# A change to a kernel

A Trainium2 kernel in raw Bass. Each change is traced through the code before it is run; then its result is given, and at the end why.

## The inputs

From the reference program:

~~~python
kernel_name = 'mk_seq_preln_d1_jaxref_r8_99ad74'
_drawn_inputs = setup_inputs
def setup_inputs(seed: int=0):
    np.random.seed(seed)
    _w = jnp.asarray
    def _L0_attn_setup():
        import jax, jax.numpy as jnp
        import numpy as np
        import math
        HIDDEN = 512
        NUM_HEADS = 32
        HEAD_DIM = HIDDEN // NUM_HEADS
        SCALE = 1.0 / HEAD_DIM
        def _alibi_slopes(n_heads: int) -> np.ndarray:
            cp2 = 2 ** math.floor(math.log2(n_heads))
            base = 2 ** (-2 ** (-(math.log2(cp2) - 3)))
            slopes = base ** np.arange(1, cp2 + 1, dtype=np.float32)
            if cp2 != n_heads:
                extra_base = 2 ** (-2 ** (-(math.log2(2 * cp2) - 3)))
                n_rem = min(cp2, n_heads - cp2)
                extra = extra_base ** np.arange(1, 1 + 2 * n_rem, 2, dtype=np.float32)
                slopes = np.concatenate([slopes, extra])
            return slopes.astype(np.float32)
        key = jax.random.key(seed)
        k1, k2, k3, k4, k5 = jax.random.split(key, 5)
        B, S = (2, 256)
        return {'hidden_states': jax.random.normal(k1, (B, S, HIDDEN), dtype=jnp.float32), 'w_attn': jax.random.normal(k2, (HIDDEN, 3 * HIDDEN), dtype=jnp.float32) * 0.02, 'b_attn': jnp.zeros((3 * HIDDEN,), dtype=jnp.float32), 'w_proj': jax.random.normal(k3, (HIDDEN, HIDDEN), dtype=jnp.float32) * 0.02, 'b_proj': jnp.zeros((HIDDEN,), dtype=jnp.float32)}
    _L0_attn_in = _L0_attn_setup()
    def _L0_ffn_setup():
        import jax, jax.numpy as jnp
        import numpy as np
        HIDDEN = 512
        INTER = 1376
        key = jax.random.key(seed)
        k0, k1, k2, k3 = jax.random.split(key, 4)
        scale_h = 1.0 / np.sqrt(HIDDEN)
        scale_i = 1.0 / np.sqrt(INTER)
        return {'x': jax.random.normal(k0, (4, 32, HIDDEN), dtype=jnp.float32), 'w_gate': jax.random.normal(k1, (INTER, HIDDEN), dtype=jnp.float32) * scale_h, 'w_up': jax.random.normal(k2, (INTER, HIDDEN), dtype=jnp.float32) * scale_h, 'w_down': jax.random.normal(k3, (HIDDEN, INTER), dtype=jnp.float32) * scale_i}
    _L0_ffn_in = _L0_ffn_setup()
    _d = {'L0_attn_hidden_states': _L0_attn_in['hidden_states'], 'L0_attn_w_attn': _L0_attn_in['w_attn'], 'L0_attn_b_attn': _L0_attn_in['b_attn'], 'L0_attn_w_proj': _L0_attn_in['w_proj'], 'L0_attn_b_proj': _L0_attn_in['b_proj'], 'L0_ffn_w_gate': _L0_ffn_in['w_gate'], 'L0_ffn_w_up': _L0_ffn_in['w_up'], 'L0_ffn_w_down': _L0_ffn_in['w_down']}
    _x0 = _d['L0_attn_hidden_states']
    _d['L0_attn_hidden_states'] = jax.random.normal(jax.random.fold_in(jax.random.key(seed), 1), (4, 512, 512), dtype=_x0.dtype)
    del _x0
    return _d
def setup_inputs(seed=0):
    import zlib
    import numpy as np
    out = dict(_drawn_inputs(seed))
    spreads = {'L0_attn_b_attn': (0.0, 0.1), 'L0_attn_b_proj': (0.0, 0.1)}
    factors = {}
    for name, (base, spread) in spreads.items():
        noise = np.random.default_rng([zlib.crc32(name.encode()), seed]).standard_normal(out[name].shape)
        drawn = base * np.exp(spread * noise) if base else spread * noise
        out[name] = jnp.asarray(drawn.astype(out[name].dtype))
    for name, factor in factors.items():
        out[name] = (out[name] * factor).astype(out[name].dtype)
    return out
~~~

## The kernel

This version passes the check below. Parts that the changes do not touch are left out, as marked.

~~~python
from contextlib import ExitStack
import numpy as np
import concourse.bass as bass
from concourse import mybir
F32 = mybir.dt.float32
F32R = mybir.dt.float32r
BF16 = mybir.dt.bfloat16
ACT = mybir.ActivationFunctionType
ALU = mybir.AluOpType
AX = mybir.AxisListType
P = 128
B, S, D = 4, 512, 512
H, HD = 32, 16
F = 1376
KT = D // P
TT = S // P
HG = P // HD
G = H // HG
NQ = H // 4
QG = NQ // G
SLOTS = 4
# ... lines 22 to 29 left out
K_EXP = ROW_X + 5
WIDE = (512, 512, 256)
COL0 = (0, 512, 1024)
# ... lines 33 to 45 stand in the diff
    return sum(kind in BY_ACT for kind, _ in TILES[:n + 1])
def dve_reads(n):
    return sum(kind in BY_DVE for kind, _ in TILES[:n + 1])
def before_in_bank(n):
# ... lines 50 to 56 stand in the diff
def bf16_part(x):
    return (x.view(np.uint32) & np.uint32(0xFFFF0000)).view(np.float32)
def extra_rows():
    s, parts = slopes() * np.float32(HD), []
# ... lines 61 to 65 left out
    one = np.ones(S, np.float32)
    return np.concatenate(parts), np.stack([pos, one, pos, one, pos])
def rounds(b, per, k=0):
    return (b + 1) * per + k
# ... lines 70 to 82 stand in the diff
        last = dve.tensor_scalar(dst[:, t, :], src[:, t, :], mv[:, t, 0:1], rstd[:, t:t + 1], ALU.subtract, ALU.mult)
    return last
def inverse_deviation(pool, apart, mv, rstd, minus_half, moments_ready, var_ready, rstd_ready, count):
    wait_apart(pool, apart, moments_ready, count)
    pool.tensor_scalar(mv[:, :, 1], mv[:, :, 1], EPS, None, ALU.add).then_inc(var_ready, 1)
    pool.wait_ge(var_ready, count)
    pool.tensor_tensor(rstd[:, :], mv[:, :, 1], minus_half[:, :], ALU.pow).then_inc(rstd_ready, 1)
def kernel_body(nc, x_d, wqkv_d, bqkv_d, wproj_d, bproj_d, wgu_d, wd_d, qx_d, kx_d, out_d):
    with ExitStack() as whole:
        bank = [whole.enter_context(nc.psum_tensor(f"bank{i}", [P, 512], F32)) for i in range(8)]
        ident = whole.enter_context(nc.sbuf_tensor("ident", [P, P], F32))
        minus_half = whole.enter_context(nc.sbuf_tensor("minus_half", [P, TT], F32))
        x1_dram = nc.dram_tensor("x1_dram", [B, TT, P, D], F32, kind="Internal").ap()
        attention(nc, x_d, wqkv_d, bqkv_d, wproj_d, bproj_d, qx_d, kx_d, x1_dram, bank, ident, minus_half)
        ffn(nc, x1_dram, wgu_d, wd_d, out_d, bank, ident, minus_half)
def attention(nc, x_d, wqkv_d, bqkv_d, wproj_d, bproj_d, qx_d, kx_d, x1_dram, bank, ident, minus_half):
    x_v = x_d.rearrange("b (t p) d -> b t p d", p=P)
    stack_dram = nc.dram_tensor("stack_dram", [2, G, TERMS, P, S], BF16, kind="Internal").ap()
    slopes_dram = nc.dram_tensor("slopes_dram", [3, H, S], BF16, kind="Internal").ap()
    pv_dram = nc.dram_tensor("pv_dram", [G, QG * P, S], F32, kind="Internal").ap()
    with ExitStack() as ctx:
        def sb(name, shape, dt=F32):
            return ctx.enter_context(nc.sbuf_tensor(name, shape, dt))
        def sem(name):
            return ctx.enter_context(nc.semaphore(name))
        wqkv_hi = sb("wqkv_hi", [P, KT, 3 * D], F32R)
        wqkv_lo = sb("wqkv_lo", [P, KT, 3 * D], F32R)
        wproj_hi = sb("wproj_hi", [P, KT, D], F32R)
        wproj_lo = sb("wproj_lo", [P, KT, D], F32R)
        bias_qkv = sb("bias_qkv", [P, 3 * G])
        bproj = sb("bproj", [P, D])
# ... lines 114 to 116 left out
        xt = sb("xt", [P, TT, D])
        stats = sb("stats", [P, TT, 6])
        mv = sb("mv", [P, TT, 2])
# ... lines 120 to 125 stand in the diff
        k_st = sb("k_st", [P, SLOTS, 4, S], BF16)
        pt = sb("pt", [P, PT_RING, NBLK * P])
        v_nat = sb("v_nat", [P, TT, H, 2 * HD])
        bm = sb("bm", [P, 4, NBLK])
        mx = sb("mx", [P, 4, TT])
# ... lines 131 to 144 stand in the diff
        zeroed = sem("zeroed")
        masks_made = sem("masks_made")
        w_hi_done = sem("w_hi_done")
        w_split = sem("w_split")
        w_split_v = sem("w_split_v")
        setup_done = sem("setup_done")
        slopes_cast = sem("slopes_cast")
        slopes_stored = sem("slopes_stored")
        x_in = [sem(f"x_in{t}") for t in range(TT)]
        apart = {e: sem(f"apart_{e}") for e in ("sp", "pool", "dve", "pe")}
        step_done = sem("step_done")
        moments_ready = sem("moments_ready")
        var_ready = sem("var_ready")
        rstd_ready = sem("rstd_ready")
        normed = sem("normed")
        tile_done = sem("tile_done")
        act_read = sem("act_read")
        dve_read = sem("dve_read")
        p2_done = sem("p2_done")
        p3_done = sem("p3_done")
        parts_stored = [sem("q_stored"), sem("k_stored")]
        stacked = [sem(f"stacked{s}") for s in range(SLOTS)]
        s_done = sem("s_done")
        s_maxed = sem("s_maxed")
        m_ready = sem("m_ready")
        m_placed = [sem(f"m_placed{i}") for i in range(2)]
        t_done = sem("t_done")
        exp_done = sem("exp_done")
# ... lines 173 to 190 stand in the diff
                sp.dma_start(xt[:, t, :], x_v[0, t]).then_inc(x_in[t], 16)
            for k in range(KT):
                sp.dma_start(wqkv_raw[:, k, :], wqkv_d[k * P:(k + 1) * P, :]).then_inc(wqkv_in[k], 16)
            sp.dma_start(qx_raw, qx_d).then_inc(consts_in, 16)
            sp.dma_start(kx_raw, kx_d).then_inc(consts_in, 16)
            with nc.allow_non_contiguous_dma(reason="biases, once, a column per partition"):
                sp.dma_start(bias_qkv[:, :], bqkv_d.rearrange("(c p) -> p c", p=P)).then_inc(consts_in, 16)
            sp.dma_start(bproj[:, :], bproj_d.rearrange("(a d) -> a d", a=1).broadcast_to([P, D])).then_inc(consts_in, 16)
# ... lines 199 to 213 stand in the diff
                    q_parts, k_parts = part[:, 0, :, :], part[:, 1, :, :]
                    sources = ((q_parts[:, 0:3, :], q_parts[:, 0:2, :], q_parts[:, 0:1, :]),
                               [k_parts[:, i:i + 1, :].broadcast_to([P, n, S]) for i, n in enumerate((3, 2, 1))])
                    for c in range(2):
                        sp.wait_ge(p3_done, rounds(b, 2 * G, 2 * g + c + 1))
                        for r, n, src in zip((0, 3, 5), (3, 2, 1), sources[c]):
                            sp.dma_start(stack_dram[c, g, r:r + n].rearrange("r p s -> p r s"), src).then_inc(parts_stored[c], 16)
                def load_stacks(c):
                    g, at, s = c // QG, c % QG * 4, c % SLOTS
                    wait_apart(sp, apart["sp"], t_done, rounds(b, UNITS, QU * (c + 1 - SLOTS)))
                    for i, st in enumerate((q_st, k_st)):
                        sp.wait_ge(parts_stored[i], rounds(b, G * PARTS_INCS, (g + 1) * PARTS_INCS))
                        sp.dma_start(st[0:ROW_X, s, :, :], stack_dram[i, g].rearrange("r (e h) s -> (r e) h s", h=HG)
                                     [:, at:at + 4, :]).then_inc(stacked[s], 16)
                    sp.dma_start(q_st[ROW_X:K_EXP:2, s, :, :], slopes_dram[:, 4 * c:4 * c + 4, :]).then_inc(stacked[s], 16)
                def place_maxima(c):
                    n = 4 * TT
                    sp.wait_ge(dve_read, rounds(b, DVE_READS, dve_reads(TILE_AT["M", c])))
                    for a in range(2):
                        row = ROW_X + 1 + 2 * a
                        sp.dma_start(q_st[row:row + 1, c % SLOTS, :, :].rearrange("p h (t n) -> p (h t) n", n=P),
                                     mt[a * n:(a + 1) * n, c % 2, :]).then_inc(m_placed[c % 2], 16)
                def regroup(c):
                    g, at = c // QG, c % QG * P
# ... lines 238 to 249 stand in the diff
                load_stacks(1)
                store_parts(1)
                load_stacks(2)
                load_stacks(3)
                place_maxima(0)
# ... lines 255 to 278 stand in the diff
        def _(pool):
            for m in (ident, identb, mask_qk, mask_kq):
# ... lines 281 to 283 left out
            for m in (ident, identb):
                pool.affine_select(out=m[:, :], in_=m[:, :], compare_op=ALU.not_equal, fill=1.0, base=0,
                                   pattern=[[-1, P]], channel_multiplier=1).then_inc(masks_made, 1)
# ... lines 287 to 319 stand in the diff
                    act.wait_ge(tile_done, rounds(b, NT, n + 1))
                    return bank[TILE_BANK[n]]
                def first_part(c, g):
                    src = done("QK"[c], g)
# ... lines 324 to 331 stand in the diff
                                       ACT.Exp, scale=1.0 / HD).then_inc(exp_done, 1)
                def copy_pv(c):
                    act.wait_ge(pv_done, rounds(b, NQ, c + 1))
                    act.wait_ge(pv_stored[c % 2], rounds(b, G * 16, c // 2 * 16))
# ... lines 336 to 373 stand in the diff
            def first_step(ins):
                first_steps[0] += 1
                ins.then_inc(w_split_v, 1)
# ... lines 377 to 389 stand in the diff
            first_step(dve.tensor_tensor(wproj_lo[:, :, :], wproj_raw, wproj_hi[:, :, :].bitcast(F32), ALU.subtract))
            dve.memset(v_nat[:, :, :, HD:2 * HD], 1.0).then_inc(setup_done, 1)
            dve.wait_ge(setup_done, 1)
            with dve.Fori(0, B) as b:
                steps = [0]
                def step(ins):
                    steps[0] += 1
                    ins.then_inc(step_done, 1)
                    wait_apart(dve, apart["dve"], step_done, rounds(b, STEPS, steps[0]))
                def done(kind, i):
                    n = TILE_AT[kind, i]
                    dve.wait_ge(tile_done, rounds(b, NT, n + 1))
                    if kind in BY_ACT:
                        dve.wait_ge(act_read, rounds(b, ACT_READS, act_reads(n)))
                    return bank[TILE_BANK[n]]
                def remainder(c, g):
                    src = done("QK"[c], g)
                    dve.wait_ge(p3_done, rounds(b, 2 * G, 2 * g + c - 1))
                    dve.scalar_tensor_tensor(out=rest[:, c, :], in0=src[:, :],
                                             scalar=bias_qkv[:, c * G + g:c * G + g + 1], in1=part[:, c, 0, :],
                                             op0=ALU.add, op1=ALU.subtract).then_inc(dve_read, 1)
                def block_maxima(h):
                    for k in range(3):
                        dve.wait_ge(s_done, rounds(b, UNITS, 3 * h + k + 1))
                        dve.tensor_reduce(bm[:, h % 4, COL0[k] // P:(COL0[k] + WIDE[k]) // P],
                                          bank[k][:, 0:WIDE[k]].rearrange("p (n q) -> p n q", q=P), AX.X,
                                          ALU.max).then_inc(s_maxed, 1)
                def row_maxima(c):
                    dve.wait_ge(s_maxed, rounds(b, UNITS, QU * (c + 1)))
# ... lines 419 to 423 left out
                    step(dve.tensor_scalar(mparts[:, 0, :], flat, -1.0, None, ALU.mult))
                    dve.scalar_tensor_tensor(out=mparts[:, 1, :], in0=flat, scalar=-1.0, in1=mparts[:, 0, :],
                                             op0=ALU.mult, op1=ALU.subtract).then_inc(m_ready, 1)
                def copy_maxima(c):
# ... lines 428 to 453 stand in the diff
                        if c + 2 < NQ:
                            block_maxima(4 * (c + 2) + i)
                        if i == 0 and c + 1 < NQ:
                            copy_maxima(c + 1)
                        if i == 1 and c in (0, 2):
# ... lines 459 to 490 stand in the diff
                    back, m = before_in_bank(n)
# ... lines 492 to 509 stand in the diff
                def values(t):
                    exact_product(pe, free("V", t), [(fT_hi[:, k, t * P:(t + 1) * P], fT_lo[:, k, t * P:(t + 1) * P],
                                                      wqkv_hi[:, k, 2 * D:3 * D], wqkv_lo[:, k, 2 * D:3 * D])
# ... lines 513 to 518 stand in the diff
                    for k, tiles in enumerate(((3,), (2, 0), (1,))):
                        pe.wait_ge(s_maxed, rounds(b, UNITS, 3 * h + k - 2))
                        at = 0
                        for t in tiles:
                            n = (t + 1) * P
                            pe.matmul(bank[k][:, at:at + n], q_st[0:K_MAX, s, h % 4, t * P:(t + 1) * P],
                                      k_st[0:K_MAX, s, h % 4, 0:n], start=True, stop=False)
                            last = pe.matmul(bank[k][:, at + n - P:at + n], identb[:, :], mask_qk[:, :],
                                             start=False, stop=True)
                            at += n
                        last.then_inc(s_done, 1)
# ... lines 530 to 534 left out
                def shifted_scores(h):
# ... lines 536 to 541 left out
                    for k, tiles in enumerate(((0,), (1, 3), (2,))):
                        pe.wait_ge(exp_done, rounds(b, UNITS, 3 * h + k - 2))
                        at = 0
                        for t in tiles:
# ... lines 546 to 548 left out
                            last = pe.matmul(bank[3 + k][:, at:at + P], identb[:, :], mask_kq[:, :],
# ... lines 550 to 552 left out
                def weigh_values(c):
                    pe.wait_ge(exp_done, rounds(b, UNITS, QU * (c + 1)))
                    pe.wait_ge(pv_copied, rounds(b, NQ, c))
                    for t, at in ((0, 0), (1, 4 * P), (2, 8 * P), (3, 7 * P)):
                        n = S - t * P
                        for j in range(4):
                            last = pe.matmul(bank[6][32 * j:32 * j + 32, t * P:S], v_nat[:, t, 4 * c + j, :],
                                             pt[:, (4 * c + j) % PT_RING, at:at + n], start=(t == 0), stop=(t == TT - 1))
                    last.then_inc(pv_done, 1)
# ... lines 562 to 588 stand in the diff
                        if c + 2 < NQ:
                            scores(4 * (c + 2) + i)
                        if i == 0 and c + 1 < NQ:
# ... lines 592 to 594 left out
                        if i == 1 and c in (0, 2):
                            project(0, 2 + c // 2)
# ... lines 597 to 602 stand in the diff
def exact_product(pe, out, operands, start=True, stop=True):
    passes = [p for a_hi, a_lo, b_hi, b_lo in operands for p in ((a_hi, b_hi), (a_hi, b_lo), (a_lo, b_hi))]
    for i, (a, c) in enumerate(passes):
        last = pe.matmul(out[:, :], a, c, start=(start and i == 0), stop=(stop and i == len(passes) - 1))
    return last
def ffn(nc, x1_dram, wgu_d, wd_d, out_d, bank, ident, minus_half):
    out_v = out_d.rearrange("b (t p) d -> b t p d", p=P)
    RAW = 2
    with ExitStack() as ctx:
        def sb(name, shape, dt=F32):
            return ctx.enter_context(nc.sbuf_tensor(name, shape, dt))
        def sem(name):
            return ctx.enter_context(nc.semaphore(name))
# ... lines 616 to 621 left out
        x1 = sb("x1", [P, TT, D])
        hn = sb("hn", [P, TT, D])
        stats = sb("stats2", [P, TT, 6])
        mv = sb("mv2", [P, TT, 2])
        rstd = sb("rstd2", [P, TT])
# ... lines 627 to 636 left out
        step_done = sem("step_done2")
        apart = {e: sem(f"apart2_{e}") for e in ("pool", "dve")}
        moments_ready = sem("moments_ready2")
        var_ready = sem("var_ready2")
        rstd_ready = sem("rstd_ready2")
        normed = sem("normed2")
        t_done = sem("t_done2")
# ... lines 644 to 701 left out
        def _(dve):
            for s, n in ((step_done, FSTEPS), (normed, 1), (lo_done, KT), (gu_done, FT), (gu_lo_done, FT), (out_ready, TT)):
                dve.sem_inc(s, n)
            for f in range(FT):
# ... lines 706 to 709 left out
                dve.tensor_tensor(wd_lo[:, f, :], wd_raw[:, f % RAW, :], wd_hi[:, f, :].bitcast(F32),
                                  ALU.subtract).then_inc(w_lo_done, 1)
            with dve.Fori(0, B) as b:
                steps = [0]
                def step(ins):
                    steps[0] += 1
# ... lines 716 to 722 stand in the diff
                                      ALU.subtract).then_inc(lo_done, 1)
                for f in range(FT):
# ... lines 725 to 727 left out
                    dve.tensor_tensor(gu[:, f % 2, :], bank[5 + 2 * (f % 2)][:, :], silu[:, f % 2, :],
                                      ALU.mult).then_inc(gu_done, 1)
# ... lines 730 to 796 left out
~~~

## The check

Each version is built for the chip and then run in the instruction-level simulator with its race detector on. The run must end, and the outputs must be finite and agree with the reference within bounds. A version can fail by a data race, a semaphore race, a deadlock, NaN or inf, wrong values, a read of memory that it has not written, or a refusal by the build. The simulator fills memory that was never written with NaN and refuses most reads of bytes that still belong to an earlier tile.

## Change 1, to the kernel above

~~~diff
--- before.py
+++ after.py
@@ -33,13 +33,15 @@
 NBLK = sum(WIDE) // P
 PT_RING = 6
 SPREAD = (7, 3, 4, 5)
-TILES = ([("T", k) for k in range(KT)] + [("Q", 0), ("K", 0), ("Q", 1), ("K", 1)] + [("V", t) for t in range(TT)]
+BESIDE = (0, 1, 2, 6)
+TILES = ([("Q", 0), ("K", 0), ("V", 0), ("V", 1), ("V", 2), ("Q", 1), ("K", 1), ("V", 3)]
          + [("M", 0), ("M", 1), ("Q", 2), ("K", 2), ("M", 2), ("M", 3), ("Q", 3), ("K", 3)]
-         + [("M", c) for c in range(4, NQ)] + [("P", t) for t in range(TT)])
+         + [("M", c) for c in range(4, NQ)] + [("T", k) for k in range(KT)] + [("P", t) for t in range(TT)])
 NT = len(TILES)
 TILE_AT = {t: n for n, t in enumerate(TILES)}
-PROLOGUE = TILE_AT["V", TT - 1] + 1
-TILE_BANK = [SPREAD[n % 4] if n < PROLOGUE else SPREAD[i] if kind == "P" else 7 for n, (kind, i) in enumerate(TILES)]
+PROLOGUE = TILE_AT["M", 0]
+TILE_BANK = [SPREAD[n % 4] if n < PROLOGUE else SPREAD[i] if kind == "P" else BESIDE[i] if kind == "T" else 7
+             for n, (kind, i) in enumerate(TILES)]
 BY_ACT = "TQKV"
 BY_DVE = "TQKMP"
 def act_reads(n):
@@ -50,7 +52,7 @@
     earlier = [m for m in range(n) if TILE_BANK[m] == TILE_BANK[n]]
     return (0, earlier[-1]) if earlier else (1, max(m for m in range(NT) if TILE_BANK[m] == TILE_BANK[n]))
 ACT_READS, DVE_READS = act_reads(NT - 1), dve_reads(NT - 1)
-STEPS = 1 + 2 * NQ + G + 3
+STEPS = 2 * NQ + G + 1
 def slopes():
     start = 2.0 ** (-(2.0 ** -(np.log2(H) - 3)))
     return (start ** np.arange(1, H + 1, dtype=np.float32)).astype(np.float32)
@@ -70,13 +72,13 @@
 def wait_apart(eng, apart, semaphore, value):
     eng.wait_ge(semaphore, value)
     eng.sem_inc(apart, 1)
-def layernorm(dve, step, src, dst, stats, mv, rstd, moments_ready, rstd_ready, count):
-    for t in range(TT):
-        last = dve.bn_stats(stats[:, t, :], src[:, t, :])
-    step(last)
+def statistics(dve, src, stats, t):
+    return dve.bn_stats(stats[:, t, :], src[:, t, :])
+def moments(dve, stats, mv, moments_ready):
     for t in range(TT):
         last = dve.bn_aggr(mv[:, t, :], stats[:, t, :])
     last.then_inc(moments_ready, 1)
+def normalise(dve, src, dst, mv, rstd, moments_ready, rstd_ready, count):
     dve.wait_ge(moments_ready, count)
     dve.wait_ge(rstd_ready, count)
     for t in range(TT):
@@ -120,6 +122,8 @@
         rstd = sb("rstd", [P, TT])
         fT_hi = sb("fT_hi", [P, KT, S], F32R)
         fT_lo = sb("fT_lo", [P, KT, S], F32R)
+        aT_hi = sb("aT_hi", [P, G, S], F32R)
+        aT_lo = sb("aT_lo", [P, G, S], F32R)
         part = sb("part", [P, 2, 3, S], BF16)
         rest = sb("rest", [P, 2, S])
         q_st = sb("q_st", [P, SLOTS, 4, S], BF16)
@@ -131,14 +135,15 @@
         mparts = sb("mparts", [P, 2, 4 * TT], BF16)
         mt = sb("mt", [2 * 4 * TT, 2, P], BF16)
         pv_raw = sb("pv_raw", [P, 2, S])
-        attnT = sb("attnT", [P, 2, S])
-        sums = sb("sums", [P, 2, S])
-        xr = sb("xr", [P, 2, D])
-        qx_sb = sb("qx_sb", [3 * H, S], BF16)
+        attnT = sb("attnT", [P, S])
+        sums = sb("sums", [P, S])
+        XR_SLOTS = (2, 3)
+        xr = pt[:, XR_SLOTS[0]:XR_SLOTS[-1] + 1, :].rearrange("p a b -> p (a b)")[:, 0:TT * D].rearrange("p (t d) -> p t d", t=TT)
         wqkv_raw = pt[:, :, :].rearrange("p a b -> p (a b)")[:, 0:KT * 3 * D].rearrange("p (k n) -> p k n", k=KT)
         wproj_raw = v_nat[:, :, :, :].rearrange("p t h e -> p (t h e)")[:, 0:KT * D].rearrange("p (k n) -> p k n", k=KT)
-        qx_raw = attnT[0:3 * H, 0, :]
+        qx_raw = attnT[0:3 * H, :]
         kx_raw = pv_raw[ROW_X:K_EXP, 0, :]
+        qx_sb = part[0:3 * H, 0, 0, :]
         consts_in = sem("consts_in")
         wqkv_in = [sem(f"wqkv_in{k}") for k in range(KT)]
         wproj_in = sem("wproj_in")
@@ -173,18 +178,20 @@
         pv_done = sem("pv_done")
         pv_copied = sem("pv_copied")
         pv_stored = [sem(f"pv_stored{i}") for i in range(2)]
-        attn_in = [sem(f"attn_in{i}") for i in range(2)]
+        attn_in = sem("attn_in")
         attn_ready = sem("attn_ready")
         attn_hi = sem("attn_hi")
         attn_split = sem("attn_split")
-        xr_in = [sem(f"xr_in{s}") for s in range(2)]
+        xr_in = sem("xr_in")
+        xr_biased = sem("xr_biased")
         x1_ready = sem("x1_ready")
-        x1_stored = [sem(f"x1_stored{s}") for s in range(2)]
+        x1_stored = sem("x1_stored")
         block = ctx.enter_context(nc.Block())
         UNITS = 3 * H
         QU = 3 * 4
         STACK_INCS = 3 * 16
         PARTS_INCS = 3 * 16
+        XR_INCS = TT * 16
         @block.sync
         def _(sp):
             for t in range(TT):
@@ -199,15 +206,14 @@
             sp.dma_start(wproj_raw, wproj_d.rearrange("(k p) n -> p k n", p=P)).then_inc(wproj_in, 16)
             for s, n in ([(x, G * PARTS_INCS) for x in parts_stored] + [(x, NQ // 2 * 32) for x in m_placed]
                          + [(x, NQ // SLOTS * STACK_INCS) for x in stacked] + [(x, NQ // 2 * 16) for x in pv_stored]
-                         + [(x, G // 2 * 32) for x in attn_in] + [(x, TT // 2 * 16) for x in xr_in + x1_stored]):
+                         + [(attn_in, G * 32), (xr_in, XR_INCS), (x1_stored, XR_INCS)]):
                 sp.sem_inc(s, n)
             sp.wait_ge(slopes_cast, 1)
-            sp.dma_start(slopes_dram.rearrange("a h s -> (a h) s"), qx_sb[:, :]).then_inc(slopes_stored, 16)
+            sp.dma_start(slopes_dram.rearrange("a h s -> (a h) s"), qx_sb).then_inc(slopes_stored, 16)
             sp.wait_ge(slopes_stored, 16)
-            sp.wait_ge(setup_done, 1)
             with sp.Fori(0, B) as b:
                 def load_next_tokens():
-                    wait_apart(sp, apart["sp"], tile_done, rounds(b, NT, KT))
+                    wait_apart(sp, apart["sp"], tile_done, rounds(b - 1, NT, TILE_AT["T", KT - 1] + 1))
                     for t in range(TT):
                         sp.dma_start(xt[:, t, :], x_v[(b + 1) % B, t]).then_inc(x_in[t], 16)
                 def store_parts(g):
@@ -238,12 +244,12 @@
                     sp.wait_ge(pv_copied, rounds(b, NQ, c + 1))
                     sp.dma_start(pv_dram[g, at:at + P, :], pv_raw[:, c % 2, :]).then_inc(pv_stored[c % 2], 16)
                     if c % QG == QG - 1:
-                        wait_apart(sp, apart["sp"], attn_split, rounds(b, G, g - 1))
+                        wait_apart(sp, apart["sp"], attn_split, rounds(b, G, g))
                         for i in range(2):
                             sp.wait_ge(pv_stored[i], rounds(b, G * 16, (g + 1) * 16))
                         rows = pv_dram[g].rearrange("(h e) s -> h e s", e=2 * HD)
-                        sp.dma_start(attnT[:, g % 2, :], rows[:, 0:HD, :]).then_inc(attn_in[g % 2], 16)
-                        sp.dma_start(sums[:, g % 2, :], rows[:, HD:2 * HD, :]).then_inc(attn_in[g % 2], 16)
+                        sp.dma_start(sums[:, :], rows[:, HD:2 * HD, :]).then_inc(attn_in, 16)
+                        sp.dma_start(attnT[:, :], rows[:, 0:HD, :]).then_inc(attn_in, 16)
                 store_parts(0)
                 load_next_tokens()
                 load_stacks(0)
@@ -255,24 +261,21 @@
                 for c in range(NQ):
                     if c + 1 < NQ:
                         place_maxima(c + 1)
+                    if c in (1, 3):
+                        store_parts(2 + c // 2)
+                    if c >= 1 and c + SLOTS - 1 < NQ:
+                        load_stacks(c + SLOTS - 1)
+                    if c == NQ - 1:
+                        wait_apart(sp, apart["sp"], pv_done, rounds(b, NQ, NQ - 1))
+                        for t in range(TT):
+                            sp.dma_start(xr[:, t, :], x_v[b, t]).then_inc(xr_in, 16)
                     if c >= 1:
                         regroup(c - 1)
-                    if c in (0, 2):
-                        store_parts(2 + c // 2)
-                    if c + SLOTS < NQ:
-                        load_stacks(c + SLOTS)
-                for t in range(2):
-                    wait_apart(sp, apart["sp"], x1_stored[t], rounds(b - 1, 32, 32))
-                    sp.dma_start(xr[:, t, :], x_v[b, t]).then_inc(xr_in[t], 16)
                 regroup(NQ - 1)
                 for t in range(TT):
                     wait_apart(sp, apart["sp"], x1_ready, rounds(b, TT, t + 1))
-                    sp.dma_start(x1_dram[b, t], xr[:, t % 2, :]).then_inc(x1_stored[t % 2], 16)
-                    if t < 2:
-                        wait_apart(sp, apart["sp"], x1_stored[t], rounds(b, 32, 16))
-                        sp.dma_start(xr[:, t, :], x_v[b, t + 2]).then_inc(xr_in[t], 16)
-            for t in range(2):
-                sp.wait_ge(x1_stored[t], rounds(B - 1, 32, 32))
+                    sp.dma_start(x1_dram[b, t], xr[:, t, :]).then_inc(x1_stored, 16)
+            sp.wait_ge(x1_stored, rounds(B - 1, XR_INCS, XR_INCS))
             for t in range(TT):
                 sp.wait_ge(x_in[t], 16 * (B + 1))
         @block.gpsimd
@@ -287,33 +290,39 @@
             for m, sign in ((mask_qk, 1), (mask_kq, -1)):
                 pool.affine_select(out=m[:, :], in_=m[:, :], compare_op=ALU.is_ge, fill=NEG, base=0,
                                    pattern=[[-sign, P]], channel_multiplier=sign).then_inc(masks_made, 1)
-            pool.sem_inc(p2_done, 2 * G)
-            pool.sem_inc(p3_done, 2 * G)
+            for s, n in ((p3_done, 2 * G), (xr_biased, 1)):
+                pool.sem_inc(s, n)
             inverse_deviation(pool, apart["pool"], mv, rstd, minus_half, moments_ready, var_ready, rstd_ready, 1)
             pool.wait_ge(w_hi_done, 1)
             pool.tensor_tensor(wqkv_lo[:, 0, :], wqkv_raw[:, 0, :], wqkv_hi[:, 0, :].bitcast(F32),
                                ALU.subtract).then_inc(w_split, 1)
             with pool.Fori(0, B) as b:
-                for g in range(G):
-                    for c in range(2):
-                        n = 2 * g + c
-                        wait_apart(pool, apart["pool"], dve_read, rounds(b, DVE_READS, dve_reads(TILE_AT["QK"[c], g])))
-                        pool.tensor_copy(part[:, c, 1, :], rest[:, c, :]).then_inc(p2_done, 1)
-                        pool.wait_ge(p2_done, rounds(b, 2 * G, n + 1))
-                        pool.tensor_tensor(part[:, c, 2, :], rest[:, c, :], part[:, c, 1, :], ALU.subtract).then_inc(p3_done, 1)
+                for n in range(2 * G):
+                    c = n % 2
+                    wait_apart(pool, apart["pool"], p2_done, rounds(b, 2 * G, n + 1))
+                    pool.tensor_tensor(part[:, c, 2, :], rest[:, c, :], part[:, c, 1, :], ALU.subtract).then_inc(p3_done, 1)
                 inverse_deviation(pool, apart["pool"], mv, rstd, minus_half, moments_ready, var_ready, rstd_ready, b + 2)
+                wait_apart(pool, apart["pool"], xr_in, rounds(b, XR_INCS, XR_INCS))
+                for t in range(TT):
+                    last = pool.tensor_tensor(xr[:, t, :], xr[:, t, :], bproj[:, :], ALU.add)
+                last.then_inc(xr_biased, 1)
         @block.scalar
         def _(act):
-            act.sem_inc(act_read, ACT_READS)
-            act.sem_inc(exp_done, UNITS)
-            act.sem_inc(pv_copied, NQ)
-            act.sem_inc(attn_hi, G)
+            for s, n in ((act_read, ACT_READS - KT), (exp_done, UNITS), (pv_copied, NQ), (p2_done, 2 * G), (attn_hi, G)):
+                act.sem_inc(s, n)
             for k in range(KT):
                 act.wait_ge(wqkv_in[k], 16)
                 act.copy(wqkv_hi[:, k, :], wqkv_raw[:, k, :]).then_inc(w_hi_done, 1)
+            def transposed_hi(b):
+                for k in range(KT):
+                    n = TILE_AT["T", k]
+                    act.wait_ge(tile_done, rounds(b, NT, n + 1))
+                    act.copy(fT_hi[:, k, :], bank[TILE_BANK[n]][:, :]).then_inc(act_read, 1)
+            transposed_hi(-1)
             act.wait_ge(wproj_in, 16)
             act.copy(wproj_hi[:, :, :], wproj_raw).then_inc(w_hi_done, 1)
             act.wait_ge(consts_in, 64)
+            act.wait_ge(slopes_stored, 16)
             with act.Fori(0, B) as b:
                 def done(kind, i):
                     n = TILE_AT[kind, i]
@@ -324,8 +333,17 @@
                     act.wait_ge(parts_stored[c], rounds(b, G * PARTS_INCS, g * PARTS_INCS))
                     act.activation(part[:, c, 0, :], src[:, :], ACT.Identity,
                                    bias=bias_qkv[:, c * G + g:c * G + g + 1]).then_inc(act_read, 1)
+                def second_part(c, g):
+                    act.wait_ge(dve_read, rounds(b, DVE_READS, dve_reads(TILE_AT["QK"[c], g])))
+                    act.copy(part[:, c, 1, :], rest[:, c, :]).then_inc(p2_done, 1)
+                def copy_values(t):
+                    act.copy(v_nat[:, t, :, 0:HD],
+                             done("V", t)[:, :].rearrange("p (h e) -> p h e", e=HD)).then_inc(act_read, 1)
                 def exponentials(h):
-                    act.wait_ge(pv_done, rounds(b, NQ, (h - PT_RING) // 4 + 1))
+                    if h >= PT_RING:
+                        act.wait_ge(pv_done, rounds(b, NQ, (h - PT_RING) // 4 + 1))
+                    elif h in XR_SLOTS:
+                        act.wait_ge(x1_stored, rounds(b, XR_INCS, 0))
                     for k in range(3):
                         act.wait_ge(t_done, rounds(b, UNITS, 3 * h + k + 1))
                         act.activation(pt[:, h % PT_RING, COL0[k]:COL0[k] + WIDE[k]], bank[3 + k][:, 0:WIDE[k]],
@@ -336,38 +354,47 @@
                     act.copy(pv_raw[:, c % 2, :], bank[6][:, :]).then_inc(pv_copied, 1)
                 def attention_hi(g):
                     if g == 0:
-                        act.wait_ge(tile_done, rounds(b, NT, TILE_AT["K", G - 1] + 1))
+                        act.wait_ge(tile_done, rounds(b, NT, 0))
                     act.wait_ge(attn_ready, rounds(b, G, g + 1))
-                    act.activation(fT_hi[:, g, :], attnT[:, g % 2, :], ACT.Identity,
+                    act.activation(aT_hi[:, g, :], attnT[:, :], ACT.Identity,
                                    bias=bias_qkv[:, 2 * G + g:2 * G + g + 1]).then_inc(attn_hi, 1)
-                for k in range(KT):
-                    act.copy(fT_hi[:, k, :], done("T", k)[:, :]).then_inc(act_read, 1)
-                for g in range(2):
-                    for c in range(2):
-                        first_part(c, g)
+                for c in range(2):
+                    first_part(c, 0)
+                    second_part(c, 0)
                 act.wait_ge(w_split, 1)
                 act.wait_ge(setup_done, 1)
-                for t in range(TT):
-                    act.copy(v_nat[:, t, :, 0:HD],
-                             done("V", t)[:, :].rearrange("p (h e) -> p h e", e=HD)).then_inc(act_read, 1)
+                for t in range(3):
+                    copy_values(t)
+                for c in range(2):
+                    first_part(c, 1)
+                    second_part(c, 1)
+                copy_values(3)
                 for c in range(NQ):
+                    projected = 2 + c // 2 if c in (0, 2) else None
                     exponentials(4 * c)
+                    if c in (1, 3):
+                        second_part(1, 2 + c // 2)
                     exponentials(4 * c + 1)
-                    if c in (0, 2):
-                        first_part(0, 2 + c // 2)
+                    if projected:
+                        first_part(0, projected)
                     exponentials(4 * c + 2)
+                    if projected:
+                        second_part(0, projected)
                     if c >= 1:
                         copy_pv(c - 1)
+                    if c == 5:
+                        attention_hi(0)
                     exponentials(4 * c + 3)
-                    if c in (0, 2):
-                        first_part(1, 2 + c // 2)
-                    if c % 2 == 1 and c >= 3:
-                        attention_hi((c - 3) // 2)
+                    if projected:
+                        first_part(1, projected)
+                    if c >= NQ - 2:
+                        attention_hi(c - 5)
                 copy_pv(NQ - 1)
+                transposed_hi(b)
                 attention_hi(G - 1)
         @block.vector
         def _(dve):
-            for s, n in ((step_done, STEPS), (dve_read, DVE_READS), (s_maxed, UNITS), (m_ready, NQ),
+            for s, n in ((step_done, STEPS), (dve_read, DVE_READS - KT - TT), (s_maxed, UNITS), (m_ready, NQ),
                          (attn_ready, G), (attn_split, G), (x1_ready, TT)):
                 dve.sem_inc(s, n)
             first_steps = [0]
@@ -377,13 +404,25 @@
                 dve.wait_ge(w_split_v, first_steps[0])
             for t in range(TT):
                 dve.wait_ge(x_in[t], 16)
-            layernorm(dve, first_step, xt, xt, stats, mv, rstd, moments_ready, rstd_ready, 1).then_inc(normed, 1)
+                last = statistics(dve, xt, stats, t)
+            first_step(last)
+            moments(dve, stats, mv, moments_ready)
+            normalise(dve, xt, xt, mv, rstd, moments_ready, rstd_ready, 1).then_inc(normed, 1)
             for k in range(1, KT):
                 dve.wait_ge(w_hi_done, k + 1)
                 first_step(dve.tensor_tensor(wqkv_lo[:, k, :], wqkv_raw[:, k, :], wqkv_hi[:, k, :].bitcast(F32), ALU.subtract))
             assert first_steps[0] == qkv_split_count()
+            def transposed_lo(b):
+                for k in range(KT):
+                    n = TILE_AT["T", k]
+                    dve.wait_ge(act_read, rounds(b, ACT_READS, act_reads(n)))
+                    dve.tensor_tensor(fT_lo[:, k, :], bank[TILE_BANK[n]][:, :], fT_hi[:, k, :].bitcast(F32),
+                                      ALU.subtract).then_inc(dve_read, 1)
+            transposed_lo(-1)
+            dve.wait_ge(dve_read, DVE_READS - TT)
+            dve.sem_inc(dve_read, TT)
             dve.wait_ge(consts_in, 64)
-            dve.tensor_copy(qx_sb[:, :], qx_raw).then_inc(slopes_cast, 1)
+            dve.tensor_copy(qx_sb, qx_raw).then_inc(slopes_cast, 1)
             for s in range(SLOTS):
                 dve.tensor_copy(k_st[ROW_X:K_EXP, s, :, :], kx_raw.rearrange("p (a s) -> p a s", a=1).broadcast_to([K_EXP - ROW_X, 4, S]))
             dve.wait_ge(w_hi_done, KT + 1)
@@ -428,26 +467,37 @@
                     src = done("M", c)
                     dve.wait_ge(m_placed[c % 2], rounds(b, NQ // 2 * 32, c // 2 * 32))
                     dve.tensor_copy(mt[:, c % 2, :], src[0:2 * 4 * TT, 0:P // 2].bitcast(BF16)).then_inc(dve_read, 1)
-                def finish_group(g):
-                    dve.wait_ge(attn_in[g % 2], rounds(b, G // 2 * 32, (g // 2 + 1) * 32))
-                    step(dve.reciprocal(sums[:, g % 2, :], sums[:, g % 2, :]))
-                    dve.tensor_tensor(attnT[:, g % 2, :], attnT[:, g % 2, :], sums[:, g % 2, :], ALU.mult).then_inc(attn_ready, 1)
+                def invert_sums(g, q):
+                    dve.wait_ge(attn_in, rounds(b, G * 32, (g + 1) * 32))
+                    return dve.reciprocal(sums[:, q * P:(q + 1) * P], sums[:, q * P:(q + 1) * P])
+                def divide(g):
+                    dve.tensor_tensor(attnT[:, :], attnT[:, :], sums[:, :], ALU.mult).then_inc(attn_ready, 1)
+                def attention_lo(g):
+                    if g == 0:
+                        dve.wait_ge(tile_done, rounds(b, NT, 0))
                     dve.wait_ge(attn_hi, rounds(b, G, g + 1))
-                    dve.scalar_tensor_tensor(out=fT_lo[:, g, :], in0=attnT[:, g % 2, :],
-                                             scalar=bias_qkv[:, 2 * G + g:2 * G + g + 1], in1=fT_hi[:, g, :].bitcast(F32),
+                    dve.scalar_tensor_tensor(out=aT_lo[:, g, :], in0=attnT[:, :],
+                                             scalar=bias_qkv[:, 2 * G + g:2 * G + g + 1], in1=aT_hi[:, g, :].bitcast(F32),
                                              op0=ALU.add, op1=ALU.subtract).then_inc(attn_split, 1)
-                for k in range(KT):
-                    dve.tensor_tensor(fT_lo[:, k, :], done("T", k)[:, :], fT_hi[:, k, :].bitcast(F32),
-                                      ALU.subtract).then_inc(dve_read, 1)
-                for g in range(2):
-                    for c in range(2):
-                        remainder(c, g)
-                for h in range(4):
-                    block_maxima(h)
+                def attention_of(g):
+                    for q in range(4):
+                        last = invert_sums(g, q)
+                    step(last)
+                    divide(g)
+                remainder(0, 0)
+                remainder(1, 0)
+                block_maxima(0)
+                remainder(0, 1)
+                block_maxima(1)
+                block_maxima(2)
+                remainder(1, 1)
+                block_maxima(3)
                 row_maxima(0)
+                block_maxima(4)
+                block_maxima(5)
                 copy_maxima(0)
-                for h in range(4, 8):
-                    block_maxima(h)
+                block_maxima(6)
+                block_maxima(7)
                 row_maxima(1)
                 for c in range(NQ):
                     for i in range(4):
@@ -459,32 +509,52 @@
                             remainder(0, 2 + c // 2)
                         if i == 3 and c in (0, 2):
                             remainder(1, 2 + c // 2)
+                        if c == 4:
+                            last = invert_sums(0, i)
+                        if i == 2 and c in (1, 2, 3, 5):
+                            t = min(c - 1, 3)
+                            dve.wait_ge(x_in[t], (b + 2) * 16)
+                            stats_made = statistics(dve, xt, stats, t)
+                    if c == 4:
+                        step(last)
+                        divide(0)
                     if c + 2 < NQ:
                         row_maxima(c + 2)
-                    if c % 2 == 1 and c >= 3:
-                        finish_group((c - 3) // 2)
+                    if c == 5:
+                        attention_lo(0)
+                        step(stats_made)
+                        moments(dve, stats, mv, moments_ready)
                     if c == NQ - 2:
-                        for t in range(TT):
-                            dve.wait_ge(x_in[t], (b + 2) * 16)
-                        layernorm(dve, step, xt, xt, stats, mv, rstd, moments_ready, rstd_ready, b + 2).then_inc(normed, 1)
-                for t in range(2):
-                    dve.wait_ge(xr_in[t], rounds(b, 32, 16))
-                    last = dve.tensor_tensor(xr[:, t, :], xr[:, t, :], bproj[:, :], ALU.add)
-                step(last)
-                finish_group(G - 1)
+                        attention_of(1)
+                        normalise(dve, xt, xt, mv, rstd, moments_ready, rstd_ready, b + 2).then_inc(normed, 1)
+                        attention_lo(1)
+                    if c == NQ - 1:
+                        attention_of(2)
+                        attention_lo(2)
+                transposed_lo(b)
+                attention_of(3)
+                attention_lo(3)
+                dve.wait_ge(xr_biased, rounds(b, 1, 1))
                 for t in range(TT):
-                    if t >= 2:
-                        dve.wait_ge(xr_in[t % 2], rounds(b, 32, 32))
-                        step(dve.tensor_tensor(xr[:, t % 2, :], xr[:, t % 2, :], bproj[:, :], ALU.add))
-                    dve.tensor_tensor(xr[:, t % 2, :], done("P", t)[:, :], xr[:, t % 2, :], ALU.add).then_inc(dve_read, 1)
+                    dve.tensor_tensor(xr[:, t, :], done("P", t)[:, :], xr[:, t, :], ALU.add).then_inc(dve_read, 1)
                     dve.wait_ge(dve_read, rounds(b, DVE_READS, dve_reads(TILE_AT["P", t])))
                     dve.sem_inc(x1_ready, 1)
                 assert steps[0] == STEPS, (steps[0], STEPS)
         @block.tensor
         def _(pe):
-            for s, n in ((tile_done, NT), (s_done, UNITS), (t_done, UNITS), (pv_done, NQ)):
+            for s, n in ((tile_done, TILE_AT["T", 0]), (s_done, UNITS), (t_done, UNITS), (pv_done, NQ)):
                 pe.sem_inc(s, n)
             pe.wait_ge(masks_made, 4)
+            def transpose_tokens(b):
+                pe.wait_ge(normed, b + 2)
+                for k in range(KT):
+                    n = TILE_AT["T", k]
+                    for t in range(TT):
+                        last = pe.transpose(bank[TILE_BANK[n]][:, t * P:(t + 1) * P], xt[:, t, k * P:(k + 1) * P], ident[:, :])
+                    last.then_inc(tile_done, 1)
+            transpose_tokens(-1)
+            pe.wait_ge(tile_done, NT - TT)
+            pe.sem_inc(tile_done, TT)
             with pe.Fori(0, B) as b:
                 def free(kind, i):
                     n = TILE_AT[kind, i]
@@ -492,18 +562,11 @@
                     pe.wait_ge(act_read, rounds(b - back, ACT_READS, act_reads(m)))
                     pe.wait_ge(dve_read, rounds(b - back, DVE_READS, dve_reads(m)))
                     return bank[TILE_BANK[n]]
-                def transpose_tokens():
-                    pe.wait_ge(normed, b + 1)
-                    for k in range(KT):
-                        out = free("T", k)
-                        for t in range(TT):
-                            last = pe.transpose(out[:, t * P:(t + 1) * P], xt[:, t, k * P:(k + 1) * P], ident[:, :])
-                        last.then_inc(tile_done, 1)
                 def project(c, g):
                     if (c, g) == (0, 0):
                         pe.wait_ge(w_split, 1)
                         pe.wait_ge(w_split_v, qkv_split_count())
-                        pe.wait_ge(dve_read, rounds(b, DVE_READS, KT))
+                        pe.wait_ge(dve_read, rounds(b - 1, DVE_READS, dve_reads(TILE_AT["T", KT - 1])))
                     at = c * D + g * P
                     exact_product(pe, free("QK"[c], g), [(wqkv_hi[:, k, at:at + P], wqkv_lo[:, k, at:at + P],
                                                           fT_hi[:, k, :], fT_lo[:, k, :]) for k in range(KT)]).then_inc(tile_done, 1)
@@ -513,6 +576,8 @@
                                                      for k in range(KT)]).then_inc(tile_done, 1)
                 def scores(h):
                     c, s = h // 4, h // 4 % SLOTS
+                    if h == 0:
+                        pe.wait_ge(setup_done, 1)
                     if h % 4 == 0:
                         n = NQ // SLOTS * STACK_INCS
                         pe.wait_ge(stacked[s], rounds(b, n, (c // SLOTS + 1) * STACK_INCS))
@@ -562,27 +627,32 @@
                 def project_out():
                     outs = [free("P", t) for t in range(TT)]
                     for k in range(G):
-                        if k >= G - 2:
-                            pe.wait_ge(attn_split, rounds(b, G, k + 1))
+                        if k == 0:
+                            pe.wait_ge(w_split_v, qkv_split_count() + 1)
+                        pe.wait_ge(attn_split, rounds(b, G, k + 1))
                         for t in range(TT):
                             rows = slice(t * P, (t + 1) * P)
-                            last = exact_product(pe, outs[t], [(fT_hi[:, k, rows], fT_lo[:, k, rows], wproj_hi[:, k, :],
+                            last = exact_product(pe, outs[t], [(aT_hi[:, k, rows], aT_lo[:, k, rows], wproj_hi[:, k, :],
                                                                 wproj_lo[:, k, :])], start=(k == 0), stop=(k == G - 1))
                             if k == G - 1:
                                 last.then_inc(tile_done, 1)
-                transpose_tokens()
-                for g in range(2):
-                    project(0, g)
-                    project(1, g)
+                project(0, 0)
+                project(1, 0)
                 values(0)
                 values(1)
-                for h in range(4):
-                    scores(h)
                 values(2)
+                scores(0)
+                project(0, 1)
+                scores(1)
+                scores(2)
+                project(1, 1)
+                scores(3)
+                scores(4)
                 values(3)
+                scores(5)
                 transpose_maxima(0)
-                for h in range(4, 8):
-                    scores(h)
+                scores(6)
+                scores(7)
                 for c in range(NQ):
                     for i in range(4):
                         shifted_scores(4 * c + i)
@@ -597,6 +667,9 @@
                         if i == 3 and c in (0, 2):
                             project(1, 2 + c // 2)
                 weigh_values(NQ - 1)
+                pe.wait_ge(s_maxed, rounds(b, UNITS, UNITS))
+                pe.wait_ge(pv_copied, rounds(b, NQ, NQ))
+                transpose_tokens(b)
                 project_out()
 def qkv_split_count():
     return 1 + KT - 1
@@ -716,7 +789,11 @@
                     ins.then_inc(step_done, 1)
                     wait_apart(dve, apart["dve"], step_done, rounds(b, FSTEPS, steps[0]))
                 dve.wait_ge(x1_in, (b + 1) * 16 * TT)
-                layernorm(dve, step, x1, hn, stats, mv, rstd, moments_ready, rstd_ready, b + 1).then_inc(normed, 1)
+                for t in range(TT):
+                    last = statistics(dve, x1, stats, t)
+                step(last)
+                moments(dve, stats, mv, moments_ready)
+                normalise(dve, x1, hn, mv, rstd, moments_ready, rstd_ready, b + 1).then_inc(normed, 1)
                 for k in range(KT):
                     dve.wait_ge(hi_done, rounds(b, KT, k + 1))
                     dve.tensor_tensor(hT_lo[:, k, :], bank[4 + k][:, :], hT_hi[:, k, :].bitcast(F32),
~~~

### Trace

**Step 1, inventory in diff order.**
- Tables: T moves from the front of `TILES` to after M7. `BESIDE=(0,1,2,6)`, `PROLOGUE=TILE_AT["M",0]`, `STEPS=2*NQ+G+1`.
- `layernorm` becomes `statistics`, `moments` and `normalise`.
- Buffers: new `aT_hi`/`aT_lo`. `attnT` and `sums` become single. `xr` is a view of `pt` slots 2 and 3. `qx_sb` is a view of `part`.
- Semaphores: single `attn_in`, `xr_in`, `x1_stored`; new `xr_biased`.
- SP: no `setup_done` wait; `load_next_tokens` waits on round b-1; stacks, parts, regroup and xr loads reordered.
- Pool: only third parts, plus the bias add.
- ACT: `transposed_hi`, `second_part`, `copy_values`, new order.
- DVE: `transposed_lo`, split statistics, new attention calls.
- PE: `transpose_tokens(-1)` ahead, `transpose_tokens(b)` at the end, new prologue; `project_out` reads `aT`.
- ffn: same layernorm, spelled out.

**Step 2, tile table.** Indices: Q0 0, K0 1, V0 2, V1 3, V2 4, Q1 5, K1 6, V3 7, M0 8, M1 9, Q2 10, K2 11, M2 12, M3 13, Q3 14, K3 15, M4..M7 16..19, T 20..23, P 24..27. NT=28, ACT_READS=16, DVE_READS=24. Prologue banks are 7,3,4,5,7,3,4,5. The program orders of PE, ACT and DVE each follow this list, K2 and K3 included (`i == 3`), so the counting waits name the right reads.

**Step 3, starting counts.** `tile_done` starts at 20. Four transposes give 24, then `pe.wait_ge(tile_done, NT - TT)` and +4 give 28 = rounds(0,28,0). `act_read` is 12+4=16. `dve_read` is 24-4-4=16, +4 =20, +4 =24. `transposed_lo(-1)` at n=20 waits for act_read 13, which is the first copy. `normed` reaches 1 before the loop and `transpose_tokens(-1)` wants 1. `qkv_split_count()` is 4: one statistics step and three splits. `STEPS`: 16 from `row_maxima` (two per call by the old formula), 4 attention groups, 1 statistics = 21. All agree.

**Step 4, do T tiles collide in banks 0, 1, 2, 6?** They bypass `free`. At the end of a round PE waits for `s_maxed` UNITS and `pv_copied` NQ, which clears all four banks. Next round, `project(0, 0)` waits for dve_read of T3 at round b-1, and each DVE read follows its ACT read through `act_read`. PE stands behind that before `scores(0)` and `weigh_values(0)`. Both sides are closed.

**Step 5, banks 3, 4, 5, 7.** P1 to P3 find Q1, K1, V3 as predecessors, though shifted scores used those banks later. `weigh_values(NQ - 1)` waits for every `exp_done`, so they are free. P0 follows M7. In the next round K0, V0, V1 wait for dve counts 22, 23, 24 of the previous round, the P reads. M0 in bank 7 waits for V2: act 5. The opening lines of `shifted_scores` are left out; independently, maxima of c=0 are placed only after DVE passed `remainder(1, 1)`, though that does not order V3's ACT read. What those lines wait on is not guessed.

**Step 6, prologue ordering.** DVE: remainders (0,0), (1,0), maxima 0, (0,1), maxima 1, 2, (1,1), maxima 3, row 0, 4, 5, copy M0, 6, 7. PE's score h needs maxima h-1. Q1 comes after score 0, K1 after score 2, and score 2 needs maxima 1, which needs Q1: available. Score 4 needs maxima 3, after K1: available. M0 follows score 5, before which maxima 4 was done, and DVE asks for M0 after maxima 5. No cycle. ACT's `second_part(0,0)` waits only for tile Q0's remainder.

**Step 7, parts.** Could `second_part` overwrite a slice being stored? ACT's earlier `first_part` waited for `parts_stored[c]` at g*48. `rest` is rewritten only after p3_done 2g+c-1, and Pool's subtraction follows p2. ACT issues (0,g),(1,g) in Pool's n order; (1,2) and (1,3) come at c=1 and c=3, where SP stores them. `load_stacks(4)` follows `store_parts(2)` at c=1, in time for `scores(16)` at c=2. `load_stacks(6)` follows `store_parts(3)` at c=3, for scores 24 at c=4.

**Step 8, single attnT: does SP block itself?** At c=4, `regroup(3)` stores pv 3, then waits for attn_split 1, given by DVE at the end of c=5. Before that point c=5 needs place 5 and stack 7, both issued before the regroup. M6's copy needs places 0, 2, 4, issued. ACT's `copy_pv(4)` needs stores 0 and 2. `attention_hi(0)` stands at ACT c=5, after `divide(0)` at DVE c=4, whose load comes from SP c=2. At c=6, `place_maxima(7)` precedes `regroup(5)`, which waits for split 2; `copy_pv(5)` needs stores 1 and 3, done. After the loop, `copy_pv(7)` needs store 5. Progress holds to group 3, loaded after split 3.

**Step 9, attnT and aT lifetimes.** `attn_split` comes after `attention_lo`, which waited for `attn_hi`; hence both readers are finished before SP reloads. `aT` is rewritten after `rounds(b, NT, 0)`, when P3 of the last round is complete. Each wait on `attn_in` asks for the whole 32 of the group, as the Trainium skill (DMA: Bandwidth & Descriptors) requires of DMA counts.

**Step 10, xr inside pt.** Two slots hold 2560 elements, 2048 used. Their last heads are 26 and 27 (26%6=2, 27%6=3), read by `weigh_values(6)`; SP waits for pv_done 7. Heads 28..31 use slots 4,5,0,1. In the next round heads 2 and 3 wait for all 64 of `x1_stored`. Heads 0,1,4,5 no longer wait, yet ACT passed `copy_pv(7)`, hence pv_done 8. Pool reads `bproj` without a `consts_in` wait, but `xr_in` descends from pv_done, from exponentials, from ACT's `consts_in` wait. `xr_biased` is 1 then b+2.

**Step 11, aliases and the removed wait.** `qx_sb` covers 96 partitions of `part`; ACT waits for `slopes_stored` before `first_part`. `load_stacks` writes `k_st[0:ROW_X]`, DVE writes rows from ROW_X; PE now waits for `setup_done` at h=0. ACT's `setup_done` wait still guards `v_nat`, `pt` and `pv_raw`.

**Step 12, tokens.** `load_next_tokens` waits for b*28+24, T3 of the previous transposition. Statistics at c=1,2,3,5 cover t=0,1,2,3; `step(stats_made)` precedes `moments`; normalise at c=6 raises `normed` to b+2. fT is rewritten after T tiles, behind every projection on PE.

**Step 13, space.** Bytes per partition: weights 65536, biases 2096, three bf16 masks (inferred from unseen lines) 768, xt 8192, small statistics 144, fT 16384, aT 16384, part 6144, rest 4096, stacks 32768, pt 30720, v_nat 16384, bm/mx/mparts/mt 800, pv_raw 4096, attnT and sums 4096, ident and minus_half 528. The sum is 209136, against about 208 KiB (the Trainium skill, SBUF — State Buffer). About 3.8 KB remain.

**Step 14, weighing.** No fault was found in printed lines. The riskiest new access is xr in `pt` slots 2 and 3, closed by the `pv_done` NQ-1 wait before loading and `act.wait_ge(x1_stored, rounds(b, XR_INCS, 0))` afterwards. The unseen guard in `shifted_scores` and the narrow space margin remain. The forecast is a pass.

Verdict before the run: it passes the check (chance of passing: 83 in 100).

### Result

The version failed with a data race.

~~~text
RaceCondition: Single-core race (core 0)
READ(mx) without proper synchronization with prior op WRITE(mx) which is DVE instruction #189, but this READ is only synchronized with DVE instructions through #188.
Prior Instruction I-1836 : DVE TensorReduce wait:S[s_maxed]>=R[DVE_tmp_1831] out=[dt.float32@mx_set+3:[[16, 128], [4, 4]]] in=[dt.float32@bm_set:[[40, 128], [10, 4], [1, 4]]] op=AluOpType.max axis=AxisListType.X 
Current Instruction I-1844 : DVE TensorScalarPtr out=[dt.bfloat16@mparts_set:[[32, 128], [1, 16]]] in=[dt.float32@mx_set:[[16, 128], [1, 16]], -1] op0=AluOpType.mult reverse0=False op1=AluOpType.bypass reverse1=False apply_transpose=False is_tensor_scalar_addr=False is_scalar_tensor_tensor=False is_tensor_tensor_scan=False negate_second_output=False  update:S[step_done]++1
~~~

## Trying a fix

The message names a DVE `TensorReduce` (#189) writing `mx+3` and the `tensor_scalar` that reads `mx` in `row_maxima`; that read is ordered only through #188. The reduces stand in left-out lines, but the two steps per call in `STEPS` make it likely that a `step` follows them. `step` attaches its increment to the instruction it is given. At c=5 the change makes `stats_made` at `i == 2`, but calls `step(stats_made)` only after `row_maxima(7)`. In the queue, that increment fires before the reduces, so the first count awaited in `row_maxima(7)` can be reached without them. Only the `s_maxed` wait then orders anything, likely through #188, the last block maximum. A repair can number the statistics step before those of `row_maxima(7)`. Moving the call is enough, and `moments` may stay later. The other `step(last)` calls have no step between.

~~~diff
--- before.py
+++ after.py
@@ -519,9 +519,10 @@
                         step(last)
                         divide(0)
+                    if c == 5:
+                        step(stats_made)
                     if c + 2 < NQ:
                         row_maxima(c + 2)
                     if c == 5:
                         attention_lo(0)
-                        step(stats_made)
                         moments(dve, stats, mv, moments_ready)
                     if c == NQ - 2:
~~~

The statistics increment now has the lower count, and each later increment of `step_done` stands behind its own wait, so the waits in `row_maxima(7)` need its own instructions. `STEPS` stays 21, no buffer grows, and `moments` still follows the completed statistics. The added wait depends only on DVE work already issued, so it closes no cycle. The remaining risk is a fault later in the round, such as in the `xr` view or the attention groups, which this race stopped the run from reaching. Chance of passing: 86 in 100.

The patched version passed the check.

The run confirms that moving `step(stats_made)` ahead of `row_maxima(7)` removes the race and that none follows; the patched version was not run on a chip. The patch cures the fault. The forecast's "stands behind its own wait" is false: each increment stands before its own wait, behind the preceding one. Its "added wait" is a moved one. That a step follows the reductions was a guess at left-out lines.

## Why change 1 failed

The rule lies in `step`: `ins.then_inc(step_done, 1)` counts where the instruction stands, while number and wait belong to the place of the call. With two steps a row, as `STEPS` implies, row 7 was numbered 16 and 17 and the statistics 18, yet the statistics increment arrived first and made 16. Before the change, `layernorm` called `step(last)` directly after `bn_stats`.

A chip could be harmed: the Trainium skill's VectorE page measures stale data when a DVE op reads its predecessor's result without a semaphore. There the exposed writes are likely the row's last reduction and the printed `mparts[:, 0, :]`, whose step waits for 17, a count that the reduction's increment can make.

The trace in hindsight. Step 12 went wrong: "`step(stats_made)` precedes `moments`". It checked the position of the call and assumed that the increment sits there too. Step 3 had compared only totals ("1 statistics = 21. All agree"); 21 is right, but a total does not show the order in which increments arrive.

The printed code was enough to see the hazard: `stats_made = statistics(dve, xt, stats, t)` stands inside the i loop, and `row_maxima(c + 2)`, with a printed `step` in it, comes before `step(stats_made)`. Numbering the c=5 steps beside their instructions shows it. The starting counts of Step 3 hold, and the patched version keeps its total of 21. Step 14's "No fault was found in printed lines" fell with Step 12.

To carry over. When a change holds back an instruction handle and attaches a counted increment to it later, number the increments in instruction order and the waits in call order. Any other counted step between the two can pass one increment early, though the totals agree.
